# A change to a kernel

A Trainium2 kernel in raw Bass. Each change is traced through the code before it is run; then its result is given, and at the end why.

## The inputs

From the reference program:

~~~python
kernel_name = 'mk_perceiver_d1_seqx_r8_c2f74a'
~~~

The reference program's inputs, by name, type and shape:

~~~text
x: float32 [2, 32, 512]
ctx_4096: float32 [2, 512, 512]
fside_Bx32xSxS2_0: float32 [2, 32, 32, 512]
mask_BxSxS2_bk0: bool [2, 32, 512]
L0_xattn_Wq: float32 [512, 4096]
L0_xattn_Wk: float32 [512, 4096]
L0_xattn_Wv: float32 [512, 4096]
L0_xattn_Wo: float32 [4096, 512]
L0_attn_wq: float32 [512, 512]
L0_attn_bq: float32 [512]
L0_attn_wk: float32 [512, 512]
L0_attn_bk: float32 [512]
L0_attn_wv: float32 [512, 512]
L0_attn_bv: float32 [512]
L0_attn_wl: float32 [512, 512]
L0_attn_bl: float32 [512]
L0_ffn_w_gate: float32 [1376, 512]
L0_ffn_w_up: float32 [1376, 512]
L0_ffn_w_down: float32 [512, 1376]
~~~

## The kernel

This version passes the check below. Parts that the changes do not touch are left out, as marked.

~~~python
import concourse.bass as bass
from concourse import mybir
from contextlib import ExitStack
FP32 = mybir.dt.float32
BF16 = mybir.dt.bfloat16
INT32 = mybir.dt.int32
UINT8 = mybir.dt.uint8
ALU = mybir.AluOpType
ACT = mybir.ActivationFunctionType
AX = mybir.AxisListType
ABSMAX = bass.bass_isa.ReduceOp.absmax
MAX = bass.bass_isa.ReduceOp.max
P = 128
B, S, D = 2, 32, 512
KEYS = 512
ROWS = B * S
DH = 128
HG = 4
GROUPS = 32 // HG
DC = D // P
KC = KEYS // P
LOW = KEYS - P
NH, HD = 32, 16
INTER = 1376
HI = INTER // 2
IC = -(-HI // P)
ITAIL = HI - (IC - 1) * P
HALF_D = D // 2
# ... lines 29 to 33 left out
def perceiver_layer(nc, x, wq, wk, wv, wo, ctx, fside, mask, awq, awk, awv, abq, abk, abv,
                    wgate, wup, wdown, wdown_tail, consts, out):
    stack = ExitStack()
    with stack:
# ... lines 38 to 41 left out
        def sem(name):
            return stack.enter_context(nc.semaphore(name))
# ... lines 44 to 46 left out
        wq_sb = [sb(f"wq_sb{s}", [P, W4]) for s in range(2)]
        wk_sb = [sb(f"wk_sb{s}", [P, W4]) for s in range(2)]
        wv_sb = [sb(f"wv_sb{s}", [P, W4]) for s in range(2)]
        wo_sb = [sb(f"wo_sb{s}", [P, W4]) for s in range(2)]
        prob = [sb(f"prob{s}", [P, B, KEYS]) for s in range(2)]
        ctxT_sb = sb("ctxT_sb", [P, B, DC, KEYS])
        ctx_sb = sb("ctx_sb", [P, B, KC, D])
        xT = sb("xT", [P, DC, ROWS])
        const_sb = sb("const_sb", [P, 5, P])
        ident, fold, to_v, to_tok, swap = (const_sb[:, i, :] for i in range(5))
# ... lines 57 to 59 left out
        live_all = sb("live_all", [P, 1])
        live_int = sb("live_int", [P, 1], INT32)
        q_nat = sb("q_nat", [P, 2 * DH])
        q_T = sb("q_T", [P, 2, P])
        k_nat = sb("k_nat", [P, 2, D])
        k_T = sb("k_T", [P, B, DC, P])
        p_T = [sb(f"p_T{b}", [P, KC, P]) for b in range(B)]
        pv = sb("pv", [P, DC, HG, ROWS])
        pvf = pv[:, :, :, :].rearrange("p c h r -> p (c h r)")
        x_sb = pvf[0:ROWS, 0:D]
        xn = pvf[0:ROWS, D:2 * D]
        o_nat = sb("o_nat", [P, 2 * DH])
        o_T = sb("o_T", [P, 2, P])
        row_negmax = sb("row_negmax", [P, B])
        row_sum = sb("row_sum", [P, B])
# ... lines 75 to 77 left out
        stage = [sb(f"stage{s}", [P, 2 * IC * HALF_D]) for s in range(2)]
# ... lines 79 to 94 left out
        ps_s = ps("ps_s", [P, B, KEYS])
        ps_k = ps("ps_k", [P, 2, D])
        ps_v = ps("ps_v", [P, B, D])
# ... lines 98 to 104 stand in the diff
        stage_in = sems("stage_in")
        out_written = sem("out_written")
        xT_ready, q_nat_ready, q_T_ready = sem("xT_ready"), sem("q_nat_ready"), sem("q_T_ready")
        k_nat_ready, k_T_ready, scores_ready, p_T_ready, pv_ready = (
            sems(n) for n in ("k_nat_ready", "k_T_ready", "scores_ready", "p_T_ready", "pv_ready"))
        o_nat_ready, o_T_ready, out_added = sem("o_nat_ready"), sem("o_T_ready"), sem("out_added")
        q_nat_copied, q_T_copied = sem("q_nat_copied"), sem("q_T_copied")
        k_nat_copied, k_T_copied, p_T_copied, pv_copied = (
            sems(n) for n in ("k_nat_copied", "k_T_copied", "p_T_copied", "pv_copied"))
        o_nat_copied = sem("o_nat_copied")
        qo_emptied = sem("qo_emptied")
        maskadd_ready, side_ready = sem("maskadd_ready"), sem("side_ready")
        biased, max_ready, exp_done, inv_ready, scale_ready, probs_ready = (
            sems(n) for n in ("biased", "max_ready", "exp_done", "inv_ready", "scale_ready", "probs_ready"))
        live_ready, live_reduced, live_flag = sem("live_ready"), sem("live_reduced"), sem("live_flag")
        chan_max_ready, chan_all_ready, piece_done, tail_zeroed = (
            sem(n) for n in ("chan_max_ready", "chan_all_ready", "piece_done", "tail_zeroed"))
        inv_filled, scaled_on_pool, scaled_on_dve, scale_step = (
            sem(n) for n in ("inv_filled", "scaled_on_pool", "scaled_on_dve", "scale_step"))
        dve_step = sem("dve_step")
        xn_ready = sem("xn_ready")
        ident_bf_ready = sem("ident_bf_ready")
# ... lines 127 to 142 left out
        v_nat = p_T[1][:, :, :].rearrange("p c m -> p (c m)")
        v_flip = pvf[:, 0:512].rearrange("p (d r) -> p d r", r=32)
        e_sb = pvf[:, 512:1024].rearrange("p (n t) -> p n t", t=32)
        e_flip = prob[0][:, 0, :].rearrange("p (n h) -> p n h", h=32)
        ctx_nat = prob[0][:, 1, :].rearrange("p (d h) -> p d h", h=32)
        x2 = prob[1][:, 0, :]
        xn3 = prob[1][:, 1, :]
# ... lines 150 to 168 stand in the diff
                  "shifted head_exp e_flipped ctx_ready x2_ready sx_ready tok_perm xq_ready xqT_ready xqT_copied gate_ready "
                  "up_ready gate_scaled sig_ready h_max_ready h_swapped h_q_ready hqT_ready hqT_copied "
                  "y_ready y_done x2_tok_copied").split():
            T[n] = sem("t_" + n)
        def k_T_halves(bank):
            dst = k_T[:, :, 2 * bank:2 * bank + 2, :].rearrange("p b c (h q) -> p b (c h) q", q=S)
            return dst, ps_k[:, bank, :].rearrange("p (x b q) -> p b x q", b=B, q=S)
        def piece_views(n):
            width, chunks = (HI, DC) if n < 4 else (HALF_D, 2 * IC)
            w = stage[n % 2][:, 0:chunks * width].rearrange("p (c o) -> p c o", c=chunks)
            return w, chan_max[n % 2][:, 0:width][:, None, :].broadcast_to([P, chunks, width])
        def pv_of(b):
            dst = pv[:, :, :, b * S:(b + 1) * S].rearrange("p c h q -> p (c h) q")
            return dst, ps_v[:, b, :].rearrange("p (x q) -> p x q", q=S)
        block = stack.enter_context(nc.Block())
        def low_kept(eng):
            eng.wait_ge(live_flag, 1)
            return eng.value_load(live_int[0:1, 0:1], min_val=0, max_val=1)
        def either(eng, flag, part):
            with eng.If(flag):
                part(0)
            with eng.Else():
                part(LOW)
        def pieces_of(eng, i, part):
            for turn in range(3):
                with eng.If(i == turn):
                    part(2 * turn)
        @block.sync
# ... lines 197 to 223 stand in the diff
                    sp.wait_ge(maskadd_ready, 1)
                    sp.wait_ge(live_ready, 1)
# ... lines 226 to 264 stand in the diff
            sp.wait_ge(k_nat_ready[0], GROUPS - 1)
            sp.wait_ge(k_nat_ready[1], GROUPS - 1)
            sp.dma_start(wk_sb[0][:, :], awq).then_inc(wk_in[0], 16)
            sp.wait_ge(o_nat_ready, GROUPS - 1)
            sp.dma_start(wv_sb[0][:, :], awv).then_inc(wv_in[0], 16)
# ... lines 270 to 275 stand in the diff
                             y_sb[half * ROWS:(half + 1) * ROWS, :]).then_inc(out_written, 16)
            sp.wait_ge(out_written, 32)
        @block.gpsimd
        def _(pool):
# ... lines 280 to 290 stand in the diff
                pool.wait_ge(piece_done, n - 1)
                z = stage[n % 2][:, :].rearrange("p (h c n) -> p h c n", h=2, c=IC)
                nc.gpsimd.memset(z[:, :, IC - 1, :], 0.0).then_inc(tail_zeroed, 1)
            def channel_max(n):
                w = HI if n < 4 else HALF_D
# ... lines 296 to 316 stand in the diff
            nc.gpsimd.memset(ctx_flat[:, 0:2048], 0.0).then_inc(T["pads_zeroed"], 1)
            nc.gpsimd.memset(ctxT_flat[:, 0:3712], 0.0).then_inc(T["pads_zeroed"], 1)
# ... lines 319 to 324 stand in the diff
            for h in range(HG):
                act.dma_start(mask_u8[h * S:(h + 1) * S, :, :], mask).then_inc(mask_in, 16)
            def copy(dst, src):
                return nc.scalar.activation(dst, src, ACT.Copy)
            act.wait_ge(const_in, 16)
# ... lines 330 to 384 stand in the diff
            act.wait_ge(T["x1_ready"], 1)
            act.wait_ge(T["xn2_ready"], 1)
            copy(x1, ps_s[:, 0, :]).then_inc(T["x1_copied"], 1)
            act.wait_ge(T["hTv_ready"], 1)
            copy(hT_v[:, :, :], ps_v[:, 0, :].rearrange("p (c m) -> p c m", c=DC)).then_inc(T["hTv_copied"], 1)
# ... lines 390 to 398 left out
            nc.scalar.activation(e_sb, e_sb, ACT.Exp, scale=HD ** -0.5).then_inc(T["head_exp"], 1)
# ... lines 400 to 404 left out
            copy(x2_tok[:, :], ps_out[:, 0:HALF_D]).then_inc(T["x2_tok_copied"], 1)
            act.wait_ge(T["gate_scaled"], 1)
            nc.scalar.activation(sig, g_act, ACT.Silu).then_inc(T["sig_ready"], 1)
            act.wait_ge(T["hqT_ready"], 1)
            hq_ps = ps_qo[:, 0:IC * P // 2].bitcast(BF16).rearrange("p (c m) -> p c m", c=IC)
            copy(h_T[:, 0:IC - 1, :], hq_ps[:, 0:IC - 1, :]).then_inc(T["hqT_copied"], 1)
            copy(h_T[0:ITAIL, IC - 1, :], hq_ps[0:ITAIL, IC - 1, :]).then_inc(T["hqT_copied"], 1)
        @block.vector
        def _(dve):
# ... lines 414 to 419 left out
            def layernorm(dst, src, n):
# ... lines 421 to 433 left out
            def piece_max(n):
                s = n % 2
                dve.wait_ge(stage_in[s], 16 * (n // 2 + 1) if n < 4 else 16 * 5)
                w, _ = piece_views(n)
                v.tensor_reduce(chan_max[s][:, 0:w.shape[2]], w.rearrange("p c o -> p o c"), AX.X, ALU.max,
                                apply_absolute_value=True).then_inc(chan_max_ready, 1)
            def piece_scale(n):
# ... lines 441 to 452 left out
                inv = chan_inv[:, 0:blocks // 32, None]
                v.reciprocal(inv, flip.rearrange("p (j k) -> p j k", k=32)[:, :, 0:1]).then_inc(scale_step, 1)
                dve.wait_ge(scale_step, 3 * n + 3)
                v.transpose(flip.rearrange("p (j k) -> p j k", k=32), inv.broadcast_to([P, blocks // 32, 32]))\
                    .then_inc(inv_filled, 1)
            def piece_divide(n):
                w, inv = piece_views(n)
                dve.wait_ge(inv_filled, n + 1)
                v.tensor_tensor(out=w, in0=w, in1=inv, op=ALU.mult).then_inc(scaled_on_dve, 1)
            def piece_round(n):
                w, _ = piece_views(n)
                h = n % 2
                if h:
                    dve.wait_ge(scaled_on_pool, n // 2 + 1)
                else:
                    dve.wait_ge(scaled_on_dve, n // 2 + 1)
                if n < 4:
                    dst = (gate_q, up_q)[n // 2][:, :, h * HI:(h + 1) * HI]
                else:
                    dst = down_q[:, :, :, h * HALF_D:(h + 1) * HALF_D].rearrange("p h c o -> p (h c) o")
                v.tensor_scalar(dst, w, RNE, RNE, ALU.add, ALU.subtract).then_inc(piece_done, 1)
            def softmax(g, slot, k0):
                dve.wait_ge(side_ready, g + 1)
                for b in range(B):
                    p = prob[slot][:, b, k0:KEYS]
                    dve.wait_ge(scores_ready[b], g + 1)
                    v.scalar_tensor_tensor(out=p, in0=ps_s[:, b, k0:KEYS], scalar=DH ** -0.5, in1=p,
                                           op0=ALU.mult, op1=ALU.add).then_inc(biased[b], 1)
                    dve.wait_ge(biased[b], g + 1)
                    v.tensor_reduce(row_negmax[:, b:b + 1], p, AX.X, ALU.max, negate=True).then_inc(max_ready[b], 1)
                for b in range(B):
                    p = prob[slot][:, b, k0:KEYS]
                    dve.wait_ge(exp_done[b], g + 1)
                    v.reciprocal(row_inv[:, b:b + 1], row_sum[:, b:b + 1]).then_inc(inv_ready[b], 1)
                    dve.wait_ge(inv_ready[b], g + 1)
                    v.scalar_tensor_tensor(out=row_scale[:, b:b + 1], in0=row_negmax[:, b:b + 1], scalar=0.1 * BIG,
                                           in1=row_inv[:, b:b + 1], op0=ALU.is_lt, op1=ALU.mult)\
                        .then_inc(scale_ready[b], 1)
                    dve.wait_ge(scale_ready[b], g + 1)
# ... lines 492 to 526 stand in the diff
            link(v.tensor_tensor(out=k_pad[:, :, 0:HD], in0=ps_k[:, 0, :].rearrange("p (h d) -> p h d", d=HD),
                                 in1=bias_bc[0].rearrange("p (h d) -> p h d", d=HD), op=ALU.add))
            v.transpose(k_flip.rearrange("p h r -> p (h r)"), k_pad.rearrange("p h e -> p (h e)")).then_inc(T["k_flipped"], 1)
# ... lines 530 to 534 left out
            link(v.tensor_tensor(out=q_pad[:, :, 0:HD], in0=ps_k[:, 1, :].rearrange("p (h d) -> p h d", d=HD),
# ... lines 536 to 538 left out
            link(v.tensor_tensor(out=v_nat, in0=ps_v[:, 0, :], in1=bias_bc[2], op=ALU.add))
            v.transpose(v_flip, v_nat.rearrange("p (t d) -> p d t", d=HD)).then_inc(T["v_flipped"], 1)
            dve.wait_ge(T["v_flipped"], 1)
# ... lines 542 to 547 stand in the diff
            v.tensor_tensor(out=e_sb, in0=sc, in1=head_max[:, :, None].broadcast_to([P, 16, 32]),
# ... lines 549 to 554 stand in the diff
            link(v.tensor_tensor(out=ctx_pad[:, :, 0:16].rearrange("p d n -> p n d"), in0=cx[:, :, 0:HD],
                                 in1=head_inv[:, :, None].broadcast_to([P, 16, HD]), op=ALU.mult))
            link(v.transpose(ctx_nat.rearrange("p d h -> p (d h)"), ctx_pad.rearrange("p d r -> p (d r)")))
# ... lines 558 to 560 left out
            link(layernorm(xn3, x2, P))
            amax, sx, inv = tok[:, 0:1], tok[:, 1:2], tok[:, 2:3]
            link(v.tensor_reduce(amax, xn3, AX.X, ALU.max, apply_absolute_value=True))
            link(v.tensor_scalar(sx, amax, 1.0 / QMAX, 1e-8, ALU.mult, ALU.max))
            v.tensor_copy(tok[:, 3:4], sx).then_inc(T["sx_ready"], 1)
# ... lines 566 to 571 stand in the diff
            halves = lambda a: a.rearrange("p (n c) -> p n c", n=2)
            dve.wait_ge(T["gate_ready"], 1)
            v.scalar_tensor_tensor(out=halves(g_act), in0=ps_k[:, :, 0:HI // 2], scalar=tok[:, 4:5], in1=halves(gate_s[:, :]),
                                   op0=ALU.mult, op1=ALU.mult).then_inc(T["gate_scaled"], 1)
            dve.wait_ge(T["up_ready"], 1)
            link(v.scalar_tensor_tensor(out=halves(u_act), in0=ps_v[:, :, 0:HI // 2], scalar=tok[:, 4:5], in1=halves(up_s[:, :]),
# ... lines 578 to 583 stand in the diff
            link(v.tensor_tensor(out=hs, in0=ps_s[:, 0, 0:1], in1=hm, op=ALU.max))
            link(v.tensor_scalar(hs, hs, 1.0 / QMAX, 1e-8, ALU.mult, ALU.max))
            link(v.reciprocal(hinv, hs))
            link(v.tensor_scalar(h_act, h_act, hinv, RNE, ALU.mult, ALU.add))
            v.tensor_scalar(h_bf, h_act, RNE, None, ALU.subtract).then_inc(T["h_q_ready"], 1)
# ... lines 589 to 591 left out
            v.tensor_tensor(out=y_sb, in0=y_sb, in1=x2_tok[:, :], op=ALU.add).then_inc(T["y_done"], 1)
        @block.tensor
        def _(pe):
            mm = nc.tensor.matmul
            tr = nc.tensor.transpose
            def lo(half):
                return slice(half * ROWS, (half + 1) * ROWS)
            pe.wait_ge(const_in, 16)
            pe.wait_ge(x_in, 16)
            mm(ps_out[:, :], ident[0:ROWS, :], x_sb, start=True, stop=True)
            pe.wait_ge(xn_ready, 1)
# ... lines 603 to 609 stand in the diff
                for c in range(DC):
                    for half in range(2):
                        last = mm(ps_qo[lo(half), 0:2 * DH], xT[:, c, :], w[:, c, half, :], start=c == 0, stop=c == DC - 1)
                last.then_inc(q_nat_ready, 1)
            def queries_T(g):
                pe.wait_ge(q_nat_copied, g + 1)
                for j in range(2):
                    last = tr(ps_qo[:, j * P:(j + 1) * P], q_nat[:, j * DH:(j + 1) * DH], ident)
                last.then_inc(q_T_ready, 1)
            def keys_side(g, slot, turn):
                pe.wait_ge(wk_in[slot], 16 * (turn + 1))
                pe.wait_ge(q_T_copied, g + 1)
                w = wk_sb[slot][:, :].rearrange("p (h n) -> p h n", h=HG)
                for j in range(2):
                    for half in range(2):
                        last = mm(ps_k[lo(half), j, :], q_T[:, j, lo(half)], w[:, 2 * j + half, :], start=True, stop=True)
                    last.then_inc(k_nat_ready[j], 1)
            def keys_side_T(g):
                for j in range(2):
                    pe.wait_ge(k_nat_copied[j], g + 1)
                for m in range(DC):
                    for j in range(2):
                        at = (m % 2) * 2 * P + j * P
                        last = tr(ps_k[:, m // 2, at:at + P], k_nat[:, j, m * P:(m + 1) * P], ident)
                    if m % 2:
                        last.then_inc(k_T_ready[m // 2], 1)
            def scores(g, k0, first):
                for j in range(2):
                    pe.wait_ge(k_T_copied[j], g + 1)
                for b in range(B):
                    if not first:
                        pe.wait_ge(p_T_copied[b], g)
                    for m in range(DC):
                        last = mm(ps_s[:, b, k0:KEYS], k_T[:, b, m, :], ctxT_sb[:, b, m, k0:KEYS], start=m == 0, stop=m == DC - 1)
                    last.then_inc(scores_ready[b], 1)
            def probs_T(g, slot, k0):
                for b in range(B):
                    pe.wait_ge(probs_ready[b], g + 1)
                    for c in range(k0 // P, KC):
                        last = tr(ps_s[:, b, c * P:(c + 1) * P], prob[slot][:, b, c * P:(c + 1) * P], ident)
                    last.then_inc(p_T_ready[b], 1)
            def probs_ctx(g, k0):
                c0 = k0 // P
                for b in range(B):
                    pe.wait_ge(p_T_copied[b], g + 1)
                    for m in range(DC):
                        for c in range(c0, KC):
                            last = mm(ps_v[:, b, m * P:(m + 1) * P], ctx_sb[:, b, c, m * P:(m + 1) * P], p_T[b][:, c, :],
                                      start=c == c0, stop=c == KC - 1)
                    last.then_inc(pv_ready[b], 1)
            def values(g, slot, turn):
                pe.wait_ge(wv_in[slot], 16 * (turn + 1))
                for b in range(B):
                    pe.wait_ge(pv_copied[b], g + 1)
                w = wv_sb[slot][:, :].rearrange("p (c h n) -> p c h n", c=DC, h=HG)
                for j in range(2):
                    for c in range(DC):
                        for half in range(2):
                            h = 2 * j + half
                            rows = pv[:, c, h, :]
                            last = mm(ps_qo[lo(half), j * DH:(j + 1) * DH], rows, w[:, c, h, :], start=c == 0, stop=c == DC - 1)
                last.then_inc(o_nat_ready, 1)
            def values_T(g):
                pe.wait_ge(o_nat_copied, g + 1)
                for j in range(2):
                    last = tr(ps_qo[:, j * P:(j + 1) * P], o_nat[:, j * DH:(j + 1) * DH], ident)
                last.then_inc(o_T_ready, 1)
            def output(g, slot, turn):
                pe.wait_ge(wo_in[slot], 16 * (turn + 1))
                pe.wait_ge(qo_emptied, g + 2)
                w = wo_sb[slot][:, :].rearrange("p (h n) -> p h n", h=HG)
                for j in range(2):
                    for half in range(2):
# ... lines 683 to 724 stand in the diff
                step(GROUPS - 1, GROUPS // 2 - 1, 1, GROUPS // 2 - 1, k0)
                step(GROUPS, None, 0, GROUPS // 2 - 1, k0, front=False)
            either(pe, kept, main)
            pe.wait_ge(T["half_copied"], 1)
            mm(ps_s[:, 0, :], fold, w_half, start=True, stop=True).then_inc(T["x1_ready"], 1)
# ... lines 730 to 736 left out
            for buf, got, have, src, dst, done in (
# ... lines 738 to 740 left out
                pe.wait_ge(got[0], 16 * (GROUPS // 2 + 1))
# ... lines 742 to 848 left out
~~~

## The check

Each version is built for the chip and then run in the instruction-level simulator with its race detector on. The run must end, and the outputs must be finite and agree with the reference within bounds. A version can fail by a data race, a semaphore race, a deadlock, NaN or inf, wrong values, a read of memory that it has not written, or a refusal by the build. The simulator fills memory that was never written with NaN and refuses most reads of bytes that still belong to an earlier tile.

## Change 1, to the kernel above

~~~diff
--- before.py
+++ after.py
@@ -98,7 +98,7 @@
         ps_qo = ps("ps_qo", [P, D])
         ps_out = ps("ps_out", [P, D])
         x_in, const_in, mask_in, ctx_in = (sem(n) for n in ("x_in", "const_in", "mask_in", "ctx_in"))
-        ctx_low_in = sem("ctx_low_in")
+        ctx_low_in, side_low_in = sem("ctx_low_in"), sem("side_low_in")
         ctxT_ready, ctxT_copied = sems("ctxT_ready"), sems("ctxT_copied")
         wq_in, wk_in, wv_in, wo_in, fside_in = (sems(n) for n in ("wq_in", "wk_in", "wv_in", "wo_in", "fside_in"))
         bias_in = sem("bias_in")
@@ -150,19 +150,13 @@
         head_max = sb("head_max", [P, 16])
         head_inv = sb("head_inv", [P, 16])
         tok = sb("tok", [P, 12])
-        g_act = stage[0][:, 0:HI]
-        u_act = stage[0][:, HI:2 * HI]
-        sig = stage[0][:, 2 * HI:3 * HI]
-        h_act = stage[1][:, 0:HI]
-        h_t = stage[1][:, HI:2 * HI]
-        at0, at1 = 3 * HI, 2 * HI + HALF_D
-        x2_tok = stage[0][:, at0:at0 + HALF_D]
-        xq_bf = stage[0][:, at0 + HALF_D:at0 + HALF_D + D // 2].bitcast(BF16)
-        xq_T = stage[0][:, at0 + HALF_D + D // 2:at0 + HALF_D + D // 2 + DC * ROWS // 2].bitcast(BF16)\
-            .rearrange("p (c m) -> p c m", c=DC)
-        h_bf = stage[1][:, at1:at1 + HI // 2].bitcast(BF16)
-        h_T = stage[1][:, at1 + HI // 2:at1 + HI // 2 + IC * P // 2].bitcast(BF16).rearrange("p (c m) -> p c m", c=IC)
-        y_sb = stage[1][:, 2 * HI:2 * HI + HALF_D]
+        g_act, u_act = wq_sb[1][:, 0:HI], wq_sb[1][:, HI:2 * HI]
+        sig, h_act = wk_sb[1][:, 0:HI], wk_sb[1][:, HI:2 * HI]
+        x2_tok, y_sb = wv_sb[1][:, 0:HALF_D], wv_sb[1][:, HALF_D:D]
+        xq_bf = wv_sb[1][:, D:D + D // 2].bitcast(BF16)
+        xq_T = wv_sb[1][:, 2 * D:2 * D + DC * ROWS // 2].bitcast(BF16).rearrange("p (c m) -> p c m", c=DC)
+        h_bf = wo_sb[1][:, 0:HI // 2].bitcast(BF16)
+        h_T = wo_sb[1][:, HI:HI + IC * P // 2].bitcast(BF16).rearrange("p (c m) -> p c m", c=IC)
         T = {}
         for n in ("half_copied x1_ready x1_copied xn2_ready hT_ready hT_copied hTv_ready hTv_copied k_ready q_ready "
                   "v_ready pads_zeroed k_flipped k_diag_ready q_flipped v_flipped v_diag_ready head_scores "
@@ -197,27 +191,25 @@
         def _(sp):
             def group_of(w, g):
                 return w[bass.ds(g, 1)].rearrange("o p n -> (o p) n")
-            def load_q_k(g, slot, wait=True):
-                if wait:
-                    sp.wait_ge(q_nat_ready, g - 1)
-                sp.dma_start(wq_sb[slot][:, :], group_of(wq, g)).then_inc(wq_in[slot], 16)
-                if wait:
-                    sp.wait_ge(k_nat_ready[0], g - 1)
-                    sp.wait_ge(k_nat_ready[1], g - 1)
-                sp.dma_start(wk_sb[slot][:, :], group_of(wk, g)).then_inc(wk_in[slot], 16)
-            def load_side(g, slot, k0, wait=True):
-                if wait:
-                    sp.wait_ge(p_T_ready[0], g - 1)
-                    sp.wait_ge(p_T_ready[1], g - 1)
+            def load(dst, src, arrived):
+                sp.dma_start(dst, src).then_inc(arrived, 16)
+            def load_front(g, slot):
+                sp.wait_ge(q_nat_ready, g + 1)
+                load(wq_sb[slot][:, :], group_of(wq, g + 2), wq_in[slot])
+                for j in range(2):
+                    sp.wait_ge(k_nat_ready[j], g + 1)
+                load(wk_sb[slot][:, :], group_of(wk, g + 2), wk_in[slot])
+            def load_side(g, slot, k0, k1=KEYS, arrived=None):
                 src = group_of(fside, g).rearrange("p (b k) -> p b k", b=B)
-                sp.dma_start(prob[slot][:, :, k0:KEYS], src[:, :, k0:KEYS]).then_inc(fside_in[slot], 16)
-            def load_v_o(g, slot, wait=True):
-                if wait:
-                    sp.wait_ge(o_nat_ready, g - 1)
-                sp.dma_start(wv_sb[slot][:, :], group_of(wv, g)).then_inc(wv_in[slot], 16)
-                if wait:
-                    sp.wait_ge(out_added, g - 1)
-                sp.dma_start(wo_sb[slot][:, :], group_of(wo, g)).then_inc(wo_in[slot], 16)
+                load(prob[slot][:, :, k0:k1], src[:, :, k0:k1], arrived or fside_in[slot])
+            def load_back(g, slot, k0):
+                for b in range(B):
+                    sp.wait_ge(p_T_ready[b], g)
+                load_side(g + 1, slot, k0)
+                sp.wait_ge(o_nat_ready, g)
+                load(wv_sb[slot][:, :], group_of(wv, g + 1), wv_in[slot])
+                sp.wait_ge(out_added, g)
+                load(wo_sb[slot][:, :], group_of(wo, g + 1), wo_in[slot])
             def load_piece(n):
                 s = n % 2
                 if n == 1:
@@ -226,39 +218,47 @@
                 if n >= 2:
                     sp.wait_ge(piece_done, n - 1)
                 if n < 4:
-                    w = (wgate, wup)[n // 2]
-                    sp.dma_start(stage[s][:, 0:DC * HI], w[n % 2]).then_inc(stage_in[s], 16)
+                    load(stage[s][:, 0:DC * HI], (wgate, wup)[n // 2][n % 2], stage_in[s])
                 else:
                     dst = stage[s][:, :].rearrange("p (h c n) -> p h c n", h=2, c=IC)
                     sp.wait_ge(tail_zeroed, n - 3)
                     for h in range(2):
-                        sp.dma_start(dst[:, h, 0:IC - 1, :], wdown[n % 2, :, h]).then_inc(stage_in[s], 16)
-                    sp.dma_start(dst[0:ITAIL, :, IC - 1, :], wdown_tail[n % 2]).then_inc(stage_in[s], 16)
-            sp.dma_start(x_sb, x).then_inc(x_in, 16)
-            load_q_k(0, 0, wait=False)
-            sp.dma_start(ctx_sb[:, :, KC - 1, :], ctx[:, :, KC - 1, :]).then_inc(ctx_in, 16)
+                        load(dst[:, h, 0:IC - 1, :], wdown[n % 2, :, h], stage_in[s])
+                    load(dst[0:ITAIL, :, IC - 1, :], wdown_tail[n % 2], stage_in[s])
+            load(x_sb, x, x_in)
+            load(wq_sb[0][:, :], group_of(wq, 0), wq_in[0])
+            load(ctx_sb[:, :, KC - 1, :], ctx[:, :, KC - 1, :], ctx_in)
+            load(wk_sb[0][:, :], group_of(wk, 0), wk_in[0])
+            load_side(0, 0, LOW)
+            load(wq_sb[1][:, :], group_of(wq, 1), wq_in[1])
             kept = low_kept(sp)
             def loads(k0):
-                load_side(0, 0, k0, wait=False)
                 if k0 < LOW:
                     for b in range(B):
-                        sp.dma_start(ctx_sb[:, b, 0:KC - 1, :], ctx[:, b, 0:KC - 1, :]).then_inc(ctx_low_in, 16)
-                load_v_o(0, 0, wait=False)
-                load_q_k(1, 1, wait=False)
-                load_side(1, 1, k0, wait=False)
-                load_v_o(1, 1, wait=False)
-                load_piece(0)
-                load_piece(1)
-                with sp.Fori(0, GROUPS // 2 - 1) as i:
-                    for s in range(2):
-                        g = 2 * i + 2 + s
-                        load_q_k(g, s)
-                        load_side(g, s, k0)
-                        load_v_o(g, s)
-                    for turn in range(2):
-                        with sp.If(i == turn):
-                            load_piece(2 * turn + 2)
-                            load_piece(2 * turn + 3)
+                        load(ctx_sb[:, b, 0:KC - 1, :], ctx[:, b, 0:KC - 1, :], ctx_low_in)
+                    load_side(0, 0, 0, LOW, side_low_in)
+                load(wk_sb[1][:, :], group_of(wk, 1), wk_in[1])
+                load(wv_sb[0][:, :], group_of(wv, 0), wv_in[0])
+                load(wo_sb[0][:, :], group_of(wo, 0), wo_in[0])
+                load_front(0, 0)
+                load_side(1, 1, k0)
+                load(wv_sb[1][:, :], group_of(wv, 1), wv_in[1])
+                load(wo_sb[1][:, :], group_of(wo, 1), wo_in[1])
+                with sp.Fori(0, 2) as i:
+                    load_front(2 * i + 1, 1)
+                    with sp.If(i == 0):
+                        load_piece(0)
+                    load_back(2 * i + 1, 0, k0)
+                    load_front(2 * i + 2, 0)
+                    with sp.If(i == 0):
+                        load_piece(1)
+                    with sp.If(i == 1):
+                        load_piece(2)
+                    load_back(2 * i + 2, 1, k0)
+                load_front(5, 1)
+                load_piece(3)
+                load_back(5, 0, k0)
+                load_back(6, 1, k0)
             either(sp, kept, loads)
             sp.wait_ge(q_nat_ready, GROUPS - 1)
             sp.dma_start(wq_sb[0][:, :], awk).then_inc(wq_in[0], 16)
@@ -270,6 +270,8 @@
             sp.wait_ge(out_added, GROUPS - 1)
             for i, a in enumerate((abk, abq, abv)):
                 sp.dma_start(bias_bc[i], a.partition_broadcast(P)).then_inc(bias_in, 16)
+            load_piece(4)
+            load_piece(5)
             sp.wait_ge(T["y_done"], 1)
             for half in range(2):
                 sp.dma_start(out[:, half * HALF_D:(half + 1) * HALF_D],
@@ -280,11 +282,15 @@
             pool.wait_ge(mask_in, 16 * HG)
             pool.wait_ge(live_ready, 1)
             nc.gpsimd.partition_all_reduce(live_all[:, :], live[:, :], P, MAX).then_inc(live_reduced, 1)
+            pool.wait_ge(live_reduced, 1)
+            nc.gpsimd.tensor_copy(live_int[:, :], live_all[:, :]).then_inc(live_flag, 1)
             nc.gpsimd.tensor_scalar(maskadd[:, :, :], mask_u8[:, :, :], -1.0, BIG, ALU.add, ALU.mult).then_inc(maskadd_ready, 1)
             kept = low_kept(pool)
             pool.wait_ge(maskadd_ready, 1)
-            def side(g, slot, turn, k0):
+            def side(g, slot, turn, k0, first=False):
                 pool.wait_ge(fside_in[slot], 16 * (turn + 1))
+                if first and k0 < LOW:
+                    pool.wait_ge(side_low_in, 16)
                 p = prob[slot][:, :, k0:KEYS]
                 nc.gpsimd.tensor_tensor(out=p, in0=p, in1=maskadd[:, :, k0:KEYS], op=ALU.add).then_inc(side_ready, 1)
             def zero_tail(n):
@@ -296,21 +302,26 @@
                 pool.wait_ge(chan_max_ready, n + 1)
                 nc.gpsimd.partition_all_reduce(chan_all[n % 2][:, 0:w], chan_max[n % 2][:, 0:w], P, ABSMAX)\
                     .then_inc(chan_all_ready, 1)
+            def divide(n):
+                pool.wait_ge(inv_filled, n + 1)
+                w, inv = piece_views(n)
+                nc.gpsimd.tensor_tensor(out=w, in0=w, in1=inv, op=ALU.mult).then_inc(scaled_on_pool, 1)
             def main(k0):
-                side(0, 0, 0, k0)
+                side(0, 0, 0, k0, first=True)
                 side(1, 1, 0, k0)
                 with pool.Fori(0, GROUPS // 2 - 1) as i:
-                    def prepare(n):
-                        channel_max(n)
-                        channel_max(n + 1)
-                        pool.wait_ge(inv_filled, n + 2)
-                        w, inv = piece_views(n + 1)
-                        nc.gpsimd.tensor_tensor(out=w, in0=w, in1=inv, op=ALU.mult).then_inc(scaled_on_pool, 1)
-                        if n == 2:
-                            zero_tail(4)
-                            zero_tail(5)
                     side(2 * i + 2, 0, i + 1, k0)
-                    pieces_of(pool, i, prepare)
+                    with pool.If(i == 0):
+                        channel_max(0)
+                    with pool.If(i == 1):
+                        channel_max(1)
+                        divide(1)
+                        channel_max(2)
+                    with pool.If(i == 2):
+                        channel_max(3)
+                        divide(3)
+                        zero_tail(4)
+                        zero_tail(5)
                     side(2 * i + 3, 1, i + 1, k0)
             either(pool, kept, main)
             pool.wait_ge(pv_ready[1], GROUPS)
@@ -319,6 +330,11 @@
             pool.wait_ge(T["pads_zeroed"], 2)
             for c in range(4):
                 nc.gpsimd.memset(v_diag[32 * c:32 * c + 32, :, c, HD:VW], 1.0).then_inc(T["pads_zeroed"], 1)
+            pool.wait_ge(T["pads_zeroed"], 6)
+            for n in (4, 5):
+                channel_max(n)
+                pool.wait_ge(chan_all_ready, n + 1)
+            divide(5)
         @block.scalar
         def _(act):
             act.dma_start(const_sb[:, :, :], consts).then_inc(const_in, 16)
@@ -330,55 +346,69 @@
             copy(ident_bf[:, :], ident).then_inc(ident_bf_ready, 1)
             act.wait_ge(xT_ready, 1)
             copy(xT[:, :, :], ps_qo[:, 0:DC * ROWS].rearrange("p (c r) -> p c r", c=DC)).then_inc(qo_emptied, 1)
-            def step(g, slot=None, k0=0, front=True, back=True):
+            def copy_context_T(n):
+                c = KC - 1 - n
+                for b in range(B):
+                    act.wait_ge(ctxT_ready[b], n + 1)
+                    copy(ctxT_sb[:, b, :, c * P:(c + 1) * P], ps_s[:, b, :].rearrange("p (m k) -> p m k", m=DC))\
+                        .then_inc(ctxT_copied[b], 1)
+            def exponentials(g, slot, k0):
+                for b in range(B):
+                    act.wait_ge(max_ready[b], g + 1)
+                    p = prob[slot][:, b, k0:KEYS]
+                    nc.scalar.activation(p, p, ACT.Exp, bias=row_negmax[:, b:b + 1],
+                                         accum_out=row_sum[:, b:b + 1]).then_inc(exp_done[b], 1)
+            def copy_q(g):
+                act.wait_ge(q_nat_ready, g + 1)
+                copy(q_nat[:, :], ps_qo[:, 0:2 * DH]).then_inc(q_nat_copied, 1)
+            def copy_q_T(g):
+                act.wait_ge(q_T_ready, g + 1)
+                copy(q_T[:, :, :].rearrange("p j r -> p (j r)"), ps_qo[:, 0:2 * P]).then_inc(q_T_copied, 1)
+            def copy_k(g):
+                for j in range(2):
+                    act.wait_ge(k_nat_ready[j], g + 1)
+                    copy(k_nat[:, j, :], ps_k[:, j, :]).then_inc(k_nat_copied[j], 1)
+            def copy_k_T(g):
+                for j in range(2):
+                    act.wait_ge(k_T_ready[j], g + 1)
+                    copy(*k_T_halves(j)).then_inc(k_T_copied[j], 1)
+            def step(g, slot, k0, front=True):
                 c0 = k0 // P
                 if front:
-                    act.wait_ge(q_nat_ready, g + 1)
-                    copy(q_nat[:, :], ps_qo[:, 0:2 * DH]).then_inc(q_nat_copied, 1)
-                if back:
-                    for b in range(B):
-                        act.wait_ge(p_T_ready[b], g)
-                        copy(p_T[b][:, c0:KC, :].rearrange("p c m -> p (c m)"), ps_s[:, b, k0:KEYS]).then_inc(p_T_copied[b], 1)
-                if front:
-                    act.wait_ge(q_T_ready, g + 1)
-                    copy(q_T[:, :, :].rearrange("p j r -> p (j r)"), ps_qo[:, 0:2 * P]).then_inc(q_T_copied, 1)
-                if back:
-                    for b in range(B):
-                        act.wait_ge(pv_ready[b], g)
-                        copy(*pv_of(b)).then_inc(pv_copied[b], 1)
-                if front:
-                    for j in range(2):
-                        act.wait_ge(k_nat_ready[j], g + 1)
-                        copy(k_nat[:, j, :], ps_k[:, j, :]).then_inc(k_nat_copied[j], 1)
-                if back:
-                    act.wait_ge(o_nat_ready, g)
-                    copy(o_nat[:, :], ps_qo[:, 0:2 * DH]).then_inc(o_nat_copied, 1)
-                if front:
-                    for j in range(2):
-                        act.wait_ge(k_T_ready[j], g + 1)
-                        copy(*k_T_halves(j)).then_inc(k_T_copied[j], 1)
-                if back:
-                    act.wait_ge(o_T_ready, g)
-                    copy(o_T[:, :, :].rearrange("p j r -> p (j r)"), ps_qo[:, 0:2 * P]).then_inc(qo_emptied, 1)
-                if front:
-                    for b in range(B):
-                        act.wait_ge(max_ready[b], g + 1)
-                        p = prob[slot][:, b, k0:KEYS]
-                        nc.scalar.activation(p, p, ACT.Exp, bias=row_negmax[:, b:b + 1],
-                                             accum_out=row_sum[:, b:b + 1]).then_inc(exp_done[b], 1)
+                    copy_q(g)
+                for b in range(B):
+                    act.wait_ge(p_T_ready[b], g)
+                    copy(p_T[b][:, c0:KC, :].rearrange("p c m -> p (c m)"), ps_s[:, b, k0:KEYS]).then_inc(p_T_copied[b], 1)
+                if front:
+                    copy_q_T(g)
+                for b in range(B):
+                    act.wait_ge(pv_ready[b], g)
+                    copy(*pv_of(b)).then_inc(pv_copied[b], 1)
+                if front:
+                    copy_k(g)
+                act.wait_ge(o_nat_ready, g)
+                copy(o_nat[:, :], ps_qo[:, 0:2 * DH]).then_inc(o_nat_copied, 1)
+                if front:
+                    copy_k_T(g)
+                act.wait_ge(o_T_ready, g)
+                copy(o_T[:, :, :].rearrange("p j r -> p (j r)"), ps_qo[:, 0:2 * P]).then_inc(qo_emptied, 1)
+                if front:
+                    exponentials(g, slot, k0)
+            copy_q(0)
+            copy_context_T(0)
+            copy_q_T(0)
+            copy_k(0)
+            copy_k_T(0)
             kept = low_kept(act)
             def main(k0):
-                for n, c in enumerate(range(KC - 1, k0 // P - 1, -1)):
-                    for b in range(B):
-                        act.wait_ge(ctxT_ready[b], n + 1)
-                        copy(ctxT_sb[:, b, :, c * P:(c + 1) * P], ps_s[:, b, :].rearrange("p (m k) -> p m k", m=DC))\
-                            .then_inc(ctxT_copied[b], 1)
-                step(0, 0, k0, back=False)
+                for n in range(1, KC - k0 // P):
+                    copy_context_T(n)
+                exponentials(0, 0, k0)
                 with act.Fori(0, GROUPS // 2 - 1) as i:
                     step(2 * i + 1, 1, k0)
                     step(2 * i + 2, 0, k0)
                 step(GROUPS - 1, 1, k0)
-                step(GROUPS, k0=k0, front=False)
+                step(GROUPS, None, k0, front=False)
             either(act, kept, main)
             act.wait_ge(out_added, GROUPS)
             copy(w_half, ps_out[:, :]).then_inc(T["half_copied"], 1)
@@ -492,35 +522,43 @@
                     v.tensor_scalar(p, p, row_scale[:, b:b + 1], None, ALU.mult).then_inc(probs_ready[b], 1)
             dve.wait_ge(mask_in, 16 * HG)
             v.tensor_reduce(live[:, :], mask_u8[:, :, 0:LOW], AX.XY, ALU.max).then_inc(live_ready, 1)
+            dve.wait_ge(x_in, 16)
+            layernorm(xn, x_sb, ROWS).then_inc(xn_ready, 1)
             for s in range(2):
                 link(v.memset(chan_all[s][:, HI:CW], 1.0))
-            dve.wait_ge(x_in, 16)
-            layernorm(xn, x_sb, ROWS).then_inc(xn_ready, 1)
-            dve.wait_ge(live_reduced, 1)
-            v.tensor_copy(live_int[:, :], live_all[:, :]).then_inc(live_flag, 1)
             kept = low_kept(dve)
+            def finish(n):
+                piece_scale(n)
+                if n % 2 == 0:
+                    piece_divide(n)
+                    piece_round(n)
             def main(k0):
                 softmax(0, 0, k0)
                 with dve.Fori(0, GROUPS // 2 - 1) as i:
-                    def measure(n):
-                        piece_max(n)
-                        piece_max(n + 1)
-                        piece_scale(n)
-                        piece_scale(n + 1)
-                    def finish(n):
-                        piece_divide(n)
-                        piece_round(n)
-                        piece_round(n + 1)
                     softmax(2 * i + 1, 1, k0)
-                    pieces_of(dve, i, measure)
+                    with dve.If(i == 1):
+                        finish(0)
+                        piece_max(1)
+                        finish(1)
+                    with dve.If(i == 2):
+                        finish(2)
+                        piece_max(3)
+                        finish(3)
                     softmax(2 * i + 2, 0, k0)
-                    pieces_of(dve, i, finish)
+                    with dve.If(i == 0):
+                        piece_max(0)
+                    with dve.If(i == 1):
+                        piece_round(1)
+                        piece_max(2)
+                    with dve.If(i == 2):
+                        piece_round(3)
                 softmax(GROUPS - 1, 1, k0)
             either(dve, kept, main)
             dve.wait_ge(T["x1_ready"], 1)
             layernorm(xn2, ps_s[:, 0, :], P).then_inc(T["xn2_ready"], 1)
             dve.wait_ge(T["hT_ready"], 1)
             v.tensor_copy(hT, ps_v[:, 1, :].rearrange("p (c m) -> p c m", c=DC)).then_inc(T["hT_copied"], 1)
+            piece_max(4)
             dve.wait_ge(bias_in, 48)
             dve.wait_ge(T["pads_zeroed"], 6)
             dve.wait_ge(T["k_ready"], 1)
@@ -542,6 +580,7 @@
             for c in (0, 1):
                 v.tensor_copy(v_diag[32 * c:32 * c + 32, :, c, 0:HD],
                               v_flip[32 * c:32 * c + 32, :, 0:16].rearrange("p d n -> p n d")).then_inc(T["v_diag_ready"], 1)
+            piece_max(5)
             dve.wait_ge(T["head_scores"], 1)
             sc = ps_s[:, 1, :].rearrange("p (n t) -> p n t", t=32)
             link(v.tensor_reduce(head_max[:, :], sc, AX.X, ALU.max))
@@ -549,6 +588,8 @@
                             op=ALU.subtract).then_inc(T["shifted"], 1)
             dve.wait_ge(T["head_exp"], 1)
             v.transpose(e_flip.rearrange("p n h -> p (n h)"), e_sb.rearrange("p n t -> p (n t)")).then_inc(T["e_flipped"], 1)
+            piece_scale(4)
+            piece_scale(5)
             dve.wait_ge(T["ctx_ready"], 1)
             cx = ps_qo[:, 0:16 * VW].rearrange("p (n e) -> p n e", e=VW)
             link(v.reciprocal(head_inv[:, :, None], cx[:, :, HD:VW]))
@@ -566,6 +607,7 @@
             link(v.reciprocal(inv, sx))
             link(v.tensor_scalar(xn3, xn3, inv, RNE, ALU.mult, ALU.add))
             v.tensor_scalar(xq_bf, xn3, RNE, None, ALU.subtract).then_inc(T["xq_ready"], 1)
+            piece_divide(4)
             dve.wait_ge(T["tok_perm"], 1)
             dve.wait_ge(T["x2_tok_copied"], 1)
             link(v.tensor_copy(tok[:, 4:5], ps_out[:, HALF_D:HALF_D + 1]))
@@ -578,6 +620,8 @@
                                         op0=ALU.mult, op1=ALU.mult))
             dve.wait_ge(T["sig_ready"], 1)
             link(v.tensor_tensor(out=h_act, in0=u_act, in1=sig, op=ALU.mult))
+            piece_round(4)
+            piece_round(5)
             hm, hs, hinv = tok[:, 5:6], tok[:, 6:7], tok[:, 7:8]
             v.tensor_reduce(hm, h_act, AX.X, ALU.max, apply_absolute_value=True).then_inc(T["h_max_ready"], 1)
             dve.wait_ge(T["h_swapped"], 1)
@@ -603,7 +647,6 @@
             for c in range(DC):
                 last = tr(ps_qo[:, c * ROWS:(c + 1) * ROWS], xn[:, c * P:(c + 1) * P], ident[0:ROWS, 0:ROWS])
             last.then_inc(xT_ready, 1)
-            kept = low_kept(pe)
             def queries(g, slot, turn):
                 pe.wait_ge(wq_in[slot], 16 * (turn + 1))
                 w = wq_sb[slot][:, :].rearrange("p (c h n) -> p c h n", c=DC, h=2)
@@ -683,42 +726,47 @@
                         last = mm(ps_out[lo(half), :], o_T[:, j, lo(half)], w[:, 2 * j + half, :],
                                   start=False, stop=False, skip_group_check=True)
                 last.then_inc(out_added, 1)
-            def step(g, turn, slot, back_turn, k0, front=True, back=True):
-                if front:
-                    pe.wait_ge(qo_emptied, g if back else 1)
+            def step(g, turn, slot, back_turn, k0, front=True):
+                if front:
+                    pe.wait_ge(qo_emptied, g)
                     queries(g, slot, turn)
-                if back:
-                    probs_T(g - 1, 1 - slot, k0)
+                probs_T(g - 1, 1 - slot, k0)
                 if front:
                     queries_T(g)
-                if back:
-                    probs_ctx(g - 1, k0)
+                probs_ctx(g - 1, k0)
                 if front:
                     keys_side(g, slot, turn)
-                if back:
-                    values(g - 1, 1 - slot, back_turn)
+                values(g - 1, 1 - slot, back_turn)
                 if front:
                     keys_side_T(g)
-                if back:
-                    values_T(g - 1)
-                if front:
-                    scores(g, k0, first=not back)
-                if back:
-                    output(g - 1, 1 - slot, back_turn)
+                values_T(g - 1)
+                if front:
+                    scores(g, k0, first=False)
+                output(g - 1, 1 - slot, back_turn)
+            def context_T(n):
+                c = KC - 1 - n
+                for b in range(B):
+                    if n:
+                        pe.wait_ge(ctxT_copied[b], n)
+                    for m in range(DC):
+                        last = tr(ps_s[:, b, m * P:(m + 1) * P], ctx_sb[:, b, c, m * P:(m + 1) * P], ident)
+                    last.then_inc(ctxT_ready[b], 1)
+            pe.wait_ge(qo_emptied, 1)
+            queries(0, 0, 0)
+            pe.wait_ge(ctx_in, 16)
+            context_T(0)
+            queries_T(0)
+            keys_side(0, 0, 0)
+            keys_side_T(0)
+            kept = low_kept(pe)
             def main(k0):
-                pe.wait_ge(ctx_in, 16)
-                for n, c in enumerate(range(KC - 1, k0 // P - 1, -1)):
-                    if n == 1:
-                        pe.wait_ge(ctx_low_in, 16 * B)
-                    for b in range(B):
-                        if n:
-                            pe.wait_ge(ctxT_copied[b], n)
-                        for m in range(DC):
-                            last = tr(ps_s[:, b, m * P:(m + 1) * P], ctx_sb[:, b, c, m * P:(m + 1) * P], ident)
-                        last.then_inc(ctxT_ready[b], 1)
+                if k0 < LOW:
+                    pe.wait_ge(ctx_low_in, 16 * B)
+                for n in range(1, KC - k0 // P):
+                    context_T(n)
                 for b in range(B):
                     pe.wait_ge(ctxT_copied[b], KC - k0 // P)
-                step(0, 0, 0, None, k0, back=False)
+                scores(0, k0, first=True)
                 with pe.Fori(0, GROUPS // 2 - 1) as i:
                     step(2 * i + 1, i, 1, i, k0)
                     step(2 * i + 2, i + 1, 0, i, k0)
~~~

### Trace

1. The diff in order.
 - Semaphore `side_low_in` is added.
 - MLP scratch moves from `stage` to slot 1 of `wq_sb`, `wk_sb`, `wv_sb`, `wo_sb`; `h_t` goes.
 - SP: group loads are split into `load_front`/`load_back`; pieces 0-3 sit inside the group stream, 4-5 after the bias loads.
 - Pool: takes over the `live_int` copy; `side` gets `first`; pieces are redistributed; 4-5 run after the pads.
 - ACT and PE: group 0's front half and `context_T(0)` move before `low_kept`.
 - DVE: pieces are redistributed; the `chan_all` memsets move behind the layernorm.

2. Scratch sizes. `wk_sb` is viewed as h=4 by 512, so W4 = 2048. HI = 688, IC = 6, ITAIL = 48. `u_act` and `h_act` end at 1376; `xq_T` ends at 1024+128 = 1152; `h_T` ends at 688+384 = 1072. `x2_tok` 0:256, `y_sb` 256:512, `xq_bf` 512:768 and `xq_T` 1024:1152 are disjoint. All fit.

3. Does a late load hit slot 1? Attention weights go to `wq_sb[0]`, `wk_sb[0]`, `wv_sb[0]`. Slot 1 last holds group 7, read by PE before `out_added` reaches 8. ACT waits for that value before `w_half`, and the first scratch write comes much later through `x1_ready`. Aliases in lines 127 to 142 are left out.

4. Do loads cover every group? Fronts: g=0 loads 2; i=0 gives 3, 4; i=1 gives 5, 6; the last gives 7. Backs: 1 to 6 load 2 to 7. `load_front(3,1)` waits `q_nat_ready` 4, so group 3 has left slot 1 before group 5 lands. `load_back(3,0)` waits `p_T_ready`, `o_nat_ready` and `out_added` at 3, so group 2 has left slot 0. The counts match `16 * (turn + 1)`.

5. Split side load. SP always loads columns 384:512 with `fside_in[0]` +16. With k0 = 0 it adds 0:384 with `side_low_in` +16, and Pool waits for both. With k0 = 384 neither the load nor the extra wait exists. Every byte read is written.

6. Live flag. Pool waits `live_ready`, reduces, waits `live_reduced` 1, copies to `live_int` and increments `live_flag`. Both operands are in SBUF, legal for GpSimd. All five readers use `low_kept`. The Trainium skill's GPSIMD page says consecutive Pool instructions do not order the cores; the explicit wait covers this read.

7. Prelude on PE and ACT. PE: `queries(0)`, `context_T(0)`, `queries_T(0)`, `keys_side(0)`, `keys_side_T(0)`. ACT: `copy_q`, `copy_context_T`, `copy_q_T`, `copy_k`, `copy_k_T`. The orders match. Could step 1's `pe.wait_ge(qo_emptied, 1)` let `queries(1)` overwrite `q_T(0)` in `ps_qo`? `keys_side(0)` already waited `q_T_copied` 1, so the bank was read. Scores with k0 = 384 need `ctxT_copied` 1; with k0 = 0, 4, after `ctx_low_in` 32. No PSUM bank has two engines on it unordered.

8. Piece 0. SP loads it after `load_front(1,1)`, which needs `keys_side(1)`. DVE at i=0 runs `softmax(2)`, then `piece_max(0)`. Pool did `side(2)`, waits `chan_max_ready` 1, then `side(3)`. `softmax(2)` needs only side 3 counts. It advances.

9. Middle trip, i=1. DVE: `softmax(3)`, scale/divide/round 0, `piece_max(1)` (SP loaded it after `k_nat_ready` 3), then scale 1 waits for Pool. Pool is at `side(4)`, which needs `load_side(4)`, gated by `p_T_ready` 3 and, earlier on SP, `k_nat_ready` 4. Both come from step 3, which needs only `softmax(2)`. Then `channel_max(1)`, `divide(1)`; DVE does `softmax(4)`, round 1, `piece_max(2)`. SP's piece 2 waits `k_nat_ready` 5 and `piece_done` 1; both are met. No cycle.

10. Trip i=2. DVE: `softmax(5)`, finish 2, `piece_max(3)`. SP's piece 3 waits `piece_done` 2 and `k_nat_ready` 6, from step 5. Pool: `side(6)` needs `p_T_ready` 5, from `softmax(4)`; then `channel_max(3)`, `divide(3)`, `zero_tail(4)` at `piece_done` 3, `zero_tail(5)` at 4. The fourth is round 3, after `softmax(6)`, whose side is ready. Then `side(7)`. This closes.

11. Reuse of `chan_max` and `chan_all`. `piece_max(3)` overwrites `chan_max[1]`, read by Pool's `divide(1)`; round 1 waited `scaled_on_pool` 1. `channel_max(2)` overwrites `chan_all[0]` after Pool waited `inv_filled` 2. For pieces 4 and 5, rounds 2 and 3 and the `inv_filled` 4 wait do the same.

12. Pieces 4 and 5. SP waits `piece_done` 3, 4 and `tail_zeroed` 1, 2. Three DMAs add 48: 32+48 = 80 = 16*5, the awaited value. Stage holds no scratch now, so nothing is overwritten. Pool finishes its pads, `channel_max` 4, 5, then waits `inv_filled` 6; DVE makes `piece_scale(4)`, `(5)` without needing anything later from Pool. Round 4 needs `scaled_on_dve` 3 (divides 0, 2, 4); round 5 needs `scaled_on_pool` 3 (1, 3, 5). All counts agree.

13. Could PE read `down_q` too early, or wait too early for `piece_done` 6? Rounds 4 and 5 stand on DVE after the gate and up results and before `h_max_ready` and `h_q_ready`. The down product depends on `hqT_copied`, downstream of `h_q_ready`; VectorE's queue is strict FIFO by the skill's PSUM page. PE's own `piece_done` wait, in lines 742 to 848, is left out. A wait for 6 ahead of the gate product would hang, but no printed line shows one.

14. Tail partitions of `h_T`: only 0:48 of chunk 5 are written, in the old and new place. Old stage bytes there were equally arbitrary, so a wider read would have been exposed before too. Whether left-out lines use `h_t` is not visible; printed ones do not.

15. Weighing. Loads, slots, counts and the Pool/DVE interleaving all close. The riskiest new access is PE's read of `down_q` after the late rounds, closed by the `h_q_ready` chain. The expectation is a pass, with leftover risk in hidden aliases and PE's hidden `piece_done` wait.

Verdict before the run: it passes the check (chance of passing: 74 in 100).

### Result

The version passed the check.

## Why change 1 passed

A near version failed with a data race:

~~~text
RaceCondition: Serialization hazard (Pool instruction with Q7 core 0 writing SBUF partitions 32-47 then Pool instruction with Q7 core 2 writing SBUF partitions 32-47): the earlier instruction is Pool instruction #38 and engine Pool is only synchronized with Pool instructions through #36 when the current instruction issues; two Q7 cores both reading, or both writing, the same 16 SBUF partitions at the same time can corrupt data and hang the Pool engine (seen on trn2 hardware). Make the Pool engine wait for the earlier instruction's completion before it issues the current one.
Earlier instruction:
[cut]
~~~

From that version to this one:

~~~diff
--- before.py
+++ after.py
@@ -151,17 +151,11 @@
         head_inv = sb("head_inv", [P, 16])
         tok = sb("tok", [P, 12])
-        g_act = stage[0][:, 0:HI]
-        u_act = stage[0][:, HI:2 * HI]
-        sig = stage[0][:, 2 * HI:3 * HI]
-        h_act = stage[1][:, 0:HI]
-        h_t = stage[1][:, HI:2 * HI]
-        at0, at1 = 3 * HI, 2 * HI + HALF_D
-        x2_tok = stage[0][:, at0:at0 + HALF_D]
-        xq_bf = stage[0][:, at0 + HALF_D:at0 + HALF_D + D // 2].bitcast(BF16)
-        xq_T = stage[0][:, at0 + HALF_D + D // 2:at0 + HALF_D + D // 2 + DC * ROWS // 2].bitcast(BF16)\
-            .rearrange("p (c m) -> p c m", c=DC)
-        h_bf = stage[1][:, at1:at1 + HI // 2].bitcast(BF16)
-        h_T = stage[1][:, at1 + HI // 2:at1 + HI // 2 + IC * P // 2].bitcast(BF16).rearrange("p (c m) -> p c m", c=IC)
-        y_sb = stage[1][:, 2 * HI:2 * HI + HALF_D]
+        g_act, u_act = wq_sb[1][:, 0:HI], wq_sb[1][:, HI:2 * HI]
+        sig, h_act = wk_sb[1][:, 0:HI], wk_sb[1][:, HI:2 * HI]
+        x2_tok, y_sb = wv_sb[1][:, 0:HALF_D], wv_sb[1][:, HALF_D:D]
+        xq_bf = wv_sb[1][:, D:D + D // 2].bitcast(BF16)
+        xq_T = wv_sb[1][:, 2 * D:2 * D + DC * ROWS // 2].bitcast(BF16).rearrange("p (c m) -> p c m", c=DC)
+        h_bf = wo_sb[1][:, 0:HI // 2].bitcast(BF16)
+        h_T = wo_sb[1][:, HI:HI + IC * P // 2].bitcast(BF16).rearrange("p (c m) -> p c m", c=IC)
         T = {}
         for n in ("half_copied x1_ready x1_copied xn2_ready hT_ready hT_copied hTv_ready hTv_copied k_ready q_ready "
@@ -337,6 +331,8 @@
             for c in range(4):
                 nc.gpsimd.memset(v_diag[32 * c:32 * c + 32, :, c, HD:VW], 1.0).then_inc(T["pads_zeroed"], 1)
+            pool.wait_ge(T["pads_zeroed"], 6)
             for n in (4, 5):
                 channel_max(n)
+                pool.wait_ge(chan_all_ready, n + 1)
             divide(5)
         @block.scalar
~~~

The place most easily broken is the new Pool work after the pads. The loop `nc.gpsimd.memset(v_diag[32 * c:32 * c + 32, ...])` starts at partition 32 for c = 1. Q7 cores are counted from the operand's start partition (a settled rule), so core 0 writes partitions 32-47. `channel_max(4)` follows; its `partition_all_reduce` writes all P partitions from 0, so there core 2 writes 32-47. Program order on Pool does not hold one core back for another, as the Trainium skill's GPSIMD page states.

`pool.wait_ge(T["pads_zeroed"], 6)` closes this: two flat memsets plus four `v_diag` memsets make 6, so all have completed. The near version lacks it, and its message names exactly core 0, then core 2, on 32-47. The pair is likely the c = 1 memset (#38) and the reduce of piece 4; sync through #36 fits the earlier wait for 2.

The same edit adds `pool.wait_ge(chan_all_ready, n + 1)` after each of the two reduces and moves the MLP scratch out of `stage`. In the near version `g_act` still lies in `stage[0][:, 0:HI]`, where piece 4 waits for its round: likely a second fault, since that run stopped at the first. Here the scratch sits in slot 1 of the weight buffers, idle after group 7.

On a chip. No chip run of this version is shown, and a pass in the simulator leaves that open.

The trace in hindsight. The forecast was right. The counts in steps 4, 8 to 10 and 12 hold on recount, among them 32 + 48 = 80 for `stage_in`, and steps 3 and 12 close the scratch move. The deciding risk was passed over: step 12 says only "Pool finishes its pads, `channel_max` 4, 5" and tests neither the core mapping of the `v_diag` memsets nor the wait for 6. Step 6 cited the right Pool rule but applied it only to `live_all`. Step 13 rested on the left-out `piece_done` wait of PE, step 3 on left-out aliases and step 14 on possible uses of `h_t`; the pass settles these for the simulator.

To carry over. When Pool instructions are placed after ones whose operand starts at another partition, map the Q7 cores of both from their start partitions.
